# A change to a kernel

A Trainium2 kernel in raw Bass. Each change is traced through the code before it is run; then its result is given, and at the end why.

## The inputs

From the reference program:

~~~python
kernel_name = 'mk_vit_tower_cls_d1_tok_img768_r4_e5889c'
~~~

The reference program's inputs, by name, type and shape:

~~~text
x: float32 [32, 3, 128, 128]
cls_tok: float32 [1, 1, 192]
L0_tok_W_proj: float32 [192, 768]
L0_tok_b_proj: float32 [192]
L0_attn_W_Q: float32 [12, 192, 64]
L0_attn_b_Q: float32 [12, 64]
L0_attn_W_K: float32 [12, 192, 64]
L0_attn_b_K: float32 [12, 64]
L0_attn_W_V: float32 [12, 192, 64]
L0_attn_b_V: float32 [12, 64]
L0_attn_W_O: float32 [12, 64, 192]
L0_attn_b_O: float32 [192]
L0_ffn_gate_weight: float32 [8, 192]
L0_ffn_gate_bias: float32 [8]
L0_ffn_w1: float32 [8, 128, 192]
L0_ffn_w2: float32 [8, 192, 128]
L0_ffn_w3: float32 [8, 128, 192]
L0_ffn_sw1: float32 [128, 192]
L0_ffn_sw2: float32 [192, 128]
L0_ffn_sw3: float32 [128, 192]
~~~

## The kernel

This version passes the check below. Parts that the changes do not touch are left out, as marked.

~~~python
from contextlib import ExitStack
import concourse.bass as bass
from concourse import mybir
F32 = mybir.dt.float32
F32R = mybir.dt.float32r
ALU = mybir.AluOpType
ACT = mybir.ActivationFunctionType
AX_X = mybir.AxisListType.X
P = 128
HUGE = 3.0e38
IGNORE = -100000.0
LN_EPS = 1e-05
SUM_EPS = 1e-06
class Signal:
    def __init__(self, sem, per_group, before=0):
        self.sem, self.per_group, self.before = sem, per_group, before
    def at(self, g, n):
        return g * self.per_group + (self.before + n)
def vit_tower(nc, xt, w_proj, w_qkv, w_o, w_gate, w_ffn, w_2, b_heads, b_tokens, cls_rows, out):
    NG, _, KC, TG = xt.shape
    D = w_proj.shape[2]
    DR = D - P
    HP = w_o.shape[1]
    DH = 64
    HD = HP * P
    NE = w_2.shape[1]
    NR = NE - 1
    NQ = DH
    NK = NQ + 1
    IMG = TG // NQ
    NT = TG // P
    SC = 2 * NK
    NH2 = HP // 2
    VR = 64
    CB = HP
    NGRP = 4
    assert D == P + DR and DR == 64 and TG == 512 and NQ == 64
    with ExitStack() as ctx:
        def sb(name, shape, dt=F32):
            return ctx.enter_context(nc.sbuf_tensor(name, shape, dt))
        def over(base, first, name, shape, dt=F32):
            return nc.alloc_sbuf_tensor_at(name, shape, dt, offset=base + 4 * first)
        def sem(name):
            return ctx.enter_context(nc.semaphore(name))
        bank = [ctx.enter_context(nc.psum_tensor(f"bank{i}", [P, 512], F32)) for i in range(8)]
        ident = sb("ident", [P, P])
# ... lines 47 to 53 stand in the diff
        NW = w_qkv.shape[2]
        qkv_a = sb("qkv_a", [P, 2, NW], F32R)
        qkv_d = sb("qkv_d", [P, 2, NW], F32R)
        NF = w_ffn.shape[2]
        ffn_a = sb("ffn_a", [P, 2, NF], F32R)
        ffn_d = sb("ffn_d", [P, 2, NF], F32R)
        gate_a = sb("gate_a", [P, 2, NR], F32R)
        gate_d = sb("gate_d", [P, 2, NR], F32R)
        gate_raw = sb("gate_raw", [P, 2, NR])
        btok = sb("btok", [P, D + NR])
        bproj, gbias = btok[:, 0:D], btok[:, D:D + NR]
        bheads = sb("bheads", [P, 3, HP])
        bq, bk, bv = (bheads[:, n, :] for n in range(3))
        crows = sb("crows", [1, 2, D])
        c_row, bo = crows[:, 0, :], crows[:, 1, :]
# ... lines 69 to 75 stand in the diff
        h1 = sb("h1", [P, NT, D])
        xn = sb("xn", [P, NT, D])
        xa_hi = sb("xa_hi", [P, TG], F32R)
        xa_lo = sb("xa_lo", [P, TG], F32R)
        xd = sb("xd", [P, TG], F32R)
        n_q, n_v, n_pt, n_s = HP * TG, NT * HD, 2 * HP * P, 2 * 2 * HP * NK
# ... lines 82 to 87 stand in the diff
        smax = sb("smax", [P, 2, 2 * HP])
        rsum = sb("rsum", [P, 2, 2 * HP])
# ... lines 90 to 96 stand in the diff
        hid_lo = over(place_base, NE * TG, "hid_lo", [P, NE, TG], F32R)
        stats1 = sb("stats1", [P, NT, 6])
        mv1 = sb("mv1", [P, NT, 2])
        stats2 = sb("stats2", [P, NT, 6])
        mv2 = sb("mv2", [P, NT, 2])
        g_lg = sb("g_lg", [P, NT, 2 * NR])
        g_sc = sb("g_sc", [P, NT, NR])
        g_s = sb("g_s", [P, NT, NR])
# ... lines 105 to 118 left out
        vblk = silu[:].rearrange("p a t -> p (a t)")[:, 0:HP * VR].rearrange("p (j c) -> p j c", j=HP)
# ... lines 120 to 126 left out
        stage = over(place_base, n_q, "stage", [P, 3, 2, WT])
        assert 6 * WT <= n_v + n_pt
        d_cls, d_small, d_wo, d_w2, d_gate = (sem(n) for n in (
            "d_cls", "d_small", "d_wo", "d_w2", "d_gate"))
        d_first = [sem(f"d_first{i}") for i in range(KC // 2)]
        d_raw = [sem(f"d_raw{i}") for i in range(3)]
        x_loaded = sem("x_loaded")
        stored = sem("stored")
# ... lines 135 to 140 stand in the diff
        tok_done = Signal(sem("tok_done"), NT)
        h0_done = Signal(sem("h0_done"), NT)
        ln1 = Signal(sem("ln1"), 2 * NT + 1)
        rstd1 = Signal(sem("rstd1"), 1)
        xn1 = Signal(sem("xn1"), NT)
        x1_turned = Signal(sem("x1_turned"), 2)
        x1_hi = Signal(sem("x1_hi"), 2)
        x1_lo = Signal(sem("x1_lo"), 2)
# ... lines 149 to 151 left out
        s_done = Signal(sem("s_done"), 2 * NT)
        s_masked = Signal(sem("s_masked"), 2 * NT)
        s_max = Signal(sem("s_max"), NT)
        s_shifted = Signal(sem("s_shifted"), NT)
        s_exp = Signal(sem("s_exp"), NT)
        s_sum = Signal(sem("s_sum"), 2 * NT)
        p_done = Signal(sem("p_done"), NT)
        p_turned = Signal(sem("p_turned"), 2 * NT)
# ... lines 160 to 167 stand in the diff
        x2_turned = Signal(sem("x2_turned"), 2)
        x2_hi = Signal(sem("x2_hi"), 2)
        x2_lo = Signal(sem("x2_lo"), 2)
        gate_done = Signal(sem("gate_done"), 1)
        NGS = 23
        gate_step = Signal(sem("gate_step"), NGS)
        g_exp = Signal(sem("g_exp"), 1)
        cw_turned = Signal(sem("cw_turned"), 1)
# ... lines 176 to 188 left out
        y_stored = Signal(stored, 32, before=32)
        A_, D_ = slice(0, P), slice(P, D)
        RW = 384
# ... lines 192 to 203 left out
        def qkv_third(i):
            n = (i + 1) % 3
            return slice(n * WT, (n + 1) * WT)
        def wait_apart(eng, semaphore, value):
            eng.wait_ge(semaphore, value)
            eng.sem_inc(waited, 1)
# ... lines 210 to 218 left out
        def _(sp):
            def third(i, w, c):
                sp.dma_start(stage[:, i, :, :], w[:, :, c]).then_inc(d_raw[i], 16)
            def first(i):
                c = slice(2 * i, 2 * i + 2)
                sp.dma_start(wproj[:, c, :], w_proj[:, c, :]).then_inc(d_first[i], 16)
                sp.dma_start(xg[:, c, :], xt[0][:, c, :]).then_inc(d_first[i], 16)
            sp.dma_start(crows[:], cls_rows).then_inc(d_cls, 16)
            first(0)
            third(0, w_qkv, qkv_third(0))
            third(1, w_qkv, qkv_third(1))
            first(1)
            third(2, w_qkv, qkv_third(2))
# ... lines 232 to 238 stand in the diff
                third(i, w_ffn, slice(i * WT, (i + 1) * WT))
            sp.dma_start(gate_raw[:], w_gate).then_inc(d_gate, 16)
            sp.dma_start(w2_raw[:, :, 1, :], w_2).then_inc(d_w2, 16)
            sp.wait_ge(tok_done.sem, tok_done.at(0, NT))
            sp.dma_start(xg[:], xt[1]).then_inc(x_loaded, 16)
            def store_group(g, t0=0, t1=NT):
                sp.wait_ge(y_kept.sem, y_kept.at(g, 2 * t1))
                for i in range(2):
                    dst = out[bass.ds(g * IMG + 2 * t0, 2 * (t1 - t0)), 1:1 + NQ, :].rearrange(
                        "(t i) q n -> i q t n", i=2)[i]
                    sp.dma_start(dst, h1[i * NQ:(i + 1) * NQ, t0:t1, :]).then_inc(stored, 16)
            with sp.Fori(0, NG - 2) as g:
                sp.wait_ge(tok_done.sem, tok_done.at(g + 1, NT))
                sp.dma_start(xg[:], xt[bass.ds(g + 2, 1)].rearrange("a p c t -> (a p) c t")
# ... lines 253 to 255 left out
            sp.wait_ge(c_dve, 18)
            sp.dma_start(out[:, 0, :].rearrange("(a b) n -> a b n", a=1),
# ... lines 258 to 260 left out
            sp.wait_ge(stored, 32 + NG * 32 + 32 + 16)
        @block.gpsimd
        def _(pool):
            steps = [0]
            def step(ins):
                ins.then_inc(pool_step, 1)
                steps[0] += 1
                pool.wait_ge(pool_step, steps[0])
            nc.gpsimd.memset(ones[:], 1.0)
            nc.gpsimd.memset(power[:], -0.5)
            nc.gpsimd.memset(vblk, 0.0)
# ... lines 272 to 276 left out
            step(nc.gpsimd.memset(ident[:], 0.0))
            step(nc.gpsimd.affine_select(out=ident[:], in_=ident[:], compare_op=ALU.not_equal, fill=1.0,
                                         base=0, pattern=[[-1, P]], channel_multiplier=1))
            nc.gpsimd.memset(const_row[:, CB:CB + 1], 1.0)
            step(nc.gpsimd.memset(pcls[:, :, :, CB:CB + 1].rearrange("p a b c -> p (a b) c"), 1.0))
            for h in range(2):
                m = causal[h * NQ:(h + 1) * NQ, 0:NQ]
                step(nc.gpsimd.affine_select(out=m, in_=m, compare_op=ALU.is_ge, fill=IGNORE,
                                             base=0, pattern=[[-1, NQ]], channel_multiplier=1))
# ... lines 286 to 294 left out
            step(nc.gpsimd.memset(oh, 0.0))
            step(nc.gpsimd.affine_select(out=oh, in_=oh, compare_op=ALU.not_equal, fill=1.0, base=0,
                                         pattern=[[-1, NR], [0, P]], channel_multiplier=1))
            step(nc.gpsimd.affine_select(out=oh, in_=oh, compare_op=ALU.not_equal, fill=1.0, base=-32,
# ... lines 299 to 302 left out
            for i in range(3):
                c = slice(i * WT, (i + 1) * WT)
                for n, w in enumerate((ffn_a, ffn_d)):
                    pool.wait_ge(f_hi, 2 * i + n + 1)
                    nc.gpsimd.tensor_tensor(w[:, 1, c], stage[:, i, n, :], w[:, 0, c].bitcast(F32),
                                            ALU.subtract).then_inc(f_lo, 1)
            pool.wait_ge(d_gate, 16)
            for n, w in enumerate((gate_a, gate_d)):
# ... lines 311 to 316 stand in the diff
                                    ALU.subtract).then_inc(f_lo, 1)
            def hidden_low(g, c):
                pool.wait_ge(f_up.sem, f_up.at(g, c + 1))
                e = expert(c)
                nc.gpsimd.tensor_tensor(hid_lo[:, e, :], hid[:, e, :], hid_hi[:, e, :].bitcast(F32),
                                        ALU.subtract).then_inc(f_low.sem, 1)
            def group(g):
                for t in range(NT):
# ... lines 325 to 330 left out
                    nc.gpsimd.tensor_tensor(pn[:, b], pr[:, :, 0:NQ],
                                            r.unsqueeze(2).to_broadcast([P, 2 * HP, NQ]), ALU.mult)
                    nc.gpsimd.tensor_tensor(
                        pcls[:, b, :, 0:HP].rearrange("p i j -> p j i"),
                        pr[:, :, NQ].rearrange("p (j i) -> p j i", i=2),
                        r.rearrange("p (j i) -> p j i", i=2), ALU.mult).then_inc(p_done.sem, 1)
            def rstd2_of(g):
                pool.wait_ge(ln2.sem, ln2.at(g, 2 * NT + 1))
# ... lines 339 to 351 left out
            pool.wait_ge(c_act, 14)
# ... lines 353 to 362 left out
        def _(pe):
            def embed(g, tiles):
                if tiles[0] == 0:
                    pe.wait_ge(x_loaded, g * 16)
                for t in tiles:
                    for c in range(KC):
                        mm = pe.matmul(bank[4 + t][:, 0:D], xg[:, c, t * P:(t + 1) * P], wproj[:, c, :],
                                       start=(c == 0), stop=(c == KC - 1))
                    mm.then_inc(tok_done.sem, 1)
            def embed_first(i):
                pe.wait_ge(d_first[i], 32)
                for c in (2 * i, 2 * i + 1):
                    for t in range(NT):
                        mm = pe.matmul(bank[4 + t][:, 0:D], xg[:, c, t * P:(t + 1) * P], wproj[:, c, :],
                                       start=(c == 0), stop=(c == KC - 1))
                        if c == KC - 1:
                            mm.then_inc(tok_done.sem, 1)
# ... lines 380 to 392 left out
            def qkv(g, chunks):
                for n in chunks:
# ... lines 395 to 399 left out
                    if n < 2 * HP:
                        parts = split_products(xa_hi[:], xa_lo[:], xd[:], qkv_a, qkv_d,
                                               slice(n * P, (n + 1) * P))
                        for i, (x, w) in enumerate(parts):
                            if n == 0 and i in (0, 2, 3):
                                wait_tokens(g, (0, None, 1, 2)[i], x1_hi, x1_lo)
                            mm = pe.matmul(dst[:], w, x, start=(i == 0), stop=(i == 4))
                    else:
                        t, half = divmod(n - 2 * HP, 2)
                        tok = slice(t * P, (t + 1) * P)
                        c0 = 2 * HD + half * (HD // 2)
                        parts = split_products(xa_hi[:, tok], xa_lo[:, tok], xd[:, tok], qkv_a, qkv_d,
                                               slice(c0, c0 + HD // 2))
                        for i, (x, w) in enumerate(parts):
                            mm = pe.matmul(dst[:, 0:HD // 2], x, w, start=(i == 0), stop=(i == 4))
                    mm.then_inc(qkv_done.sem, 1)
            def scores(g, t):
# ... lines 417 to 422 stand in the diff
                    for i in range(2):
                        c0 = ((j % NH2) * 2 + i) * NK
                        for h in range(2):
                            hs = slice(h * DH, (h + 1) * DH)
                            mm = pe.matmul(dst[j // NH2][hs, c0:c0 + NK], q[hs, j, t, i * NQ:(i + 1) * NQ],
                                           k[hs, j, 2 * t + i, :], start=True, stop=True)
                    if j % NH2 == NH2 - 1:
                        mm.then_inc(s_done.sem, 1)
            def turn_p(g, t):
                pe.wait_ge(p_done.sem, p_done.at(g, t + 1))
# ... lines 433 to 438 stand in the diff
                                          pn[:, t % 2, 2 * jj:2 * jj + 2, :].rearrange("p i k -> p (i k)"),
                                          ident[:])
                    if half == 0:
                        for h in range(2):
                            hs = slice(h * NQ, (h + 1) * NQ)
                            for i in range(2):
                                c0 = NH2 * P + i * NQ
                                mm = pe.matmul(bank[4][h * 32:(h + 1) * 32, c0:c0 + NQ],
                                               pcls[hs, t % 2, i, :], ident[hs, hs], start=True, stop=True)
                    mm.then_inc(p_turned.sem, 1)
# ... lines 449 to 455 stand in the diff
                    for h in range(2):
                        for i in range(2):
                            ks = slice(i * NQ, (i + 1) * NQ)
                            mm = pe.matmul(bank[6 + i][h * DH:(h + 1) * DH, j * NQ:(j + 1) * NQ],
                                           v[ks, t, (2 * j + h) * DH:(2 * j + h + 1) * DH],
                                           pt[ks, t % 2, j, h * NQ:(h + 1) * NQ], start=True, stop=True)
# ... lines 462 to 472 stand in the diff
                    dst = bank[2][:, t * 2 * NR:(t + 1) * 2 * NR]
                    for i, (x, w) in enumerate(((xa_hi, gate_a), (xa_lo, gate_a), (xd, gate_d))):
                        if t == 0:
                            wait_tokens(g, i, x2_hi, x2_lo)
                        mm = pe.matmul(dst, x[:, tok], w[:].rearrange("p a e -> p (a e)"),
                                       start=(i == 0), stop=(i == 2))
                mm.then_inc(gate_done.sem, 1)
            def hidden(g, c):
# ... lines 481 to 483 left out
                for n, done in ((0, f1_done), (1, f3_done)):
# ... lines 485 to 489 left out
                    parts = split_products(xa_hi[:], xa_lo[:], xd[:], ffn_a, ffn_d, slice(c0, c0 + P))
                    for i, (x, w) in enumerate(parts):
                        mm = pe.matmul(bank[4 + 2 * n + c % 2][:], w, x, start=(i == 0), stop=(i == 4))
                    mm.then_inc(done.sem, 1)
# ... lines 494 to 501 left out
            def experts(g):
                for c in range(NE):
                    hidden(g, c)
                    if c == EARLY - 1:
                        pe.wait_ge(gate_step.sem, gate_base(g, NGS))
                        for t in range(NT):
                            mm = pe.matmul(bank[3][0:40, t * P:(t + 1) * P], cw[:, t, :], ident[:],
                                           start=True, stop=True)
                        mm.then_inc(cw_turned.sem, 1)
# ... lines 511 to 516 left out
            def down(g):
                for t in range(NT):
                    for n in range(NE):
# ... lines 520 to 526 left out
                        tok = slice(t * P, (t + 1) * P)
                        pe.matmul(y_bank(t)[:, 0:2 * D], hid_hi[:, e, tok],
                                  w2[:, e].rearrange("p a n -> p (a n)"), start=(n == 0), stop=False)
                        mm = pe.matmul(y_bank(t)[:, 0:D], hid_lo[:, e, tok], w2[:, e, 0, :],
                                       start=False, stop=(n == NE - 1))
                    mm.then_inc(y_done.sem, 1)
# ... lines 533 to 536 left out
            def class_columns(n):
                pe.matmul(bank[n][:, 0:2], c_xn[:, 0:P], ones[0:1, :], start=True, stop=True)
                pe.matmul(bank[n][:, 2:4], c_xn[:, P:2 * P], ones[0:1, :], start=True, stop=True
                          ).then_inc(c_pe, 1)
            def class_row(dst, w_a, w_d, c0):
                parts = split_products(c_a_hi[:, 0:1], c_a_lo[:, 0:1], c_d[:, 0:1], w_a, w_d,
                                       slice(c0, c0 + RW))
                for i, (x, w) in enumerate(parts):
                    mm = pe.matmul(dst[0:1, 0:RW], x, w, start=(i == 0), stop=(i == 4))
                return mm
            def turn_rows(dst, row, count):
                for n in range(count):
                    mm = pe.matmul(dst[:, 2 * n:2 * n + 2], row(n), ones[0:1, :], start=True, stop=True)
                mm.then_inc(c_pe, 1)
            def class_gate():
                for i, (x, w) in enumerate(((c_a_hi, gate_a), (c_a_lo, gate_a), (c_d, gate_d))):
                    mm = pe.matmul(bank[0][0:1, 256:256 + 2 * NR], x[:, 0:1],
                                   w[:].rearrange("p a e -> p (a e)"), start=(i == 0), stop=(i == 2))
                mm.then_inc(c_pe, 1)
            def class_ffn(n):
                if n == 0:
                    pe.wait_ge(p_kept.sem, p_kept.at(NG - 1, 2 * NT))
                if n >= 4:
                    pe.wait_ge(c_act, 7 + n - 3)
                class_row(bank[4 + n % 4], ffn_a, ffn_d, n * RW).then_inc(c_pe, 1)
# ... lines 562 to 564 left out
            def class_output():
                pe.wait_ge(c_dve, 16)
                for e in range(NE):
                    pe.matmul(bank[2][0:1, 0:2 * D], c_hid[:, 0, e:e + 1],
                              w2[:, e].rearrange("p a n -> p (a n)"), start=(e == 0), stop=False)
                    mm = pe.matmul(bank[2][0:1, 0:D], c_hid[:, 1, e:e + 1], w2[:, e, 0, :],
                                   start=False, stop=(e == NE - 1))
                mm.then_inc(c_pe, 1)
# ... lines 573 to 575 left out
            pe.wait_ge(c_act, 2)
            pe.wait_ge(c_dve, 5)
            embed_first(0)
            for n in range(2):
                for i in range(2):
                    pe.wait_ge(w_hi, 2 * n + 2)
                    pe.wait_ge(w_lo, 2 * n + 2)
                    mm = class_row(bank[2 * n + i], qkv_a, qkv_d, HD + (2 * n + i) * RW)
                if n == 1:
                    mm.then_inc(c_pe, 1)
                embed_first(n + 1)
            pe.wait_ge(c_act, 3)
            turn_rows(bank[0], lambda n: c_kv[:, n * P:(n + 1) * P], 2 * HP)
            turn(0, xn1, x1_turned, bank[2], bank[4])
# ... lines 590 to 596 stand in the diff
            pe.wait_ge(w_lo, 6)
            def attention(g):
# ... lines 599 to 606 stand in the diff
                    qkv(g, range(4, 6))
                    pe.wait_ge(c_act, 6)
                    pe.wait_ge(c_dve, 13)
                    class_gate()
                    qkv(g, range(6, 2 * HP))
                    pe.wait_ge(gate_step.sem, gate_step.at(g, 1))
                else:
                    qkv(g, range(2 * HP))
# ... lines 615 to 623 left out
                values(g, 0)
                turn_p(g, 1)
                scores(g, 3)
                project(g, 0)
                values(g, 1)
                turn_p(g, 2)
                project(g, 1)
                values(g, 2)
# ... lines 632 to 637 stand in the diff
                else:
                    embed(g + 1, [0])
                project(g, 3)
            def values_of(t):
                return range(2 * HP + 2 * t, 2 * HP + 2 * t + 2)
            with pe.Fori(0, NG - 1) as g:
                attention(g)
# ... lines 645 to 651 stand in the diff
                turn(g + 1, xn1, x1_turned, bank[4], bank[5])
                down(g)
            g = NG - 1
            attention(g)
            for n in range(2, NF // RW):
                class_ffn(n)
            turn(g, xn2, x2_turned, bank[0], bank[1])
            gate(g)
# ... lines 660 to 663 left out
        def _(act):
            def split_hi(g, turned, hi, from_a, from_d):
                act.wait_ge(turned.sem, turned.at(g, 1))
                nc.scalar.copy(xa_hi[:], from_a[:]).then_inc(hi.sem, 1)
                act.wait_ge(turned.sem, turned.at(g, 2))
                nc.scalar.copy(xd[0:DR, :], from_d[0:DR, :]).then_inc(hi.sem, 1)
            def keep_qkv(g, chunks):
                for n in chunks:
# ... lines 672 to 676 left out
                    elif n < 2 * HP:
                        ins = nc.scalar.activation(k[:, n - HP, :, 0:NQ],
                                                   src[:].rearrange("p (m c) -> p m c", c=NQ), ACT.Identity,
                                                   bias=bk[:, n - HP:n - HP + 1])
                    else:
                        if n == 2 * HP:
                            act.wait_ge(f_lo, 8)
                        t, half = divmod(n - 2 * HP, 2)
                        ins = nc.scalar.copy(v[:, t, half * (HD // 2):(half + 1) * (HD // 2)],
                                             src[:, 0:HD // 2])
                    ins.then_inc(qkv_kept.sem, 1)
            def exp(g, t):
                act.wait_ge(s_shifted.sem, s_shifted.at(g, t + 1))
                nc.scalar.activation(s[:, t % 2, :], s[:, t % 2, :], ACT.Exp).then_inc(s_exp.sem, 1)
            def keep_p(g, t):
# ... lines 692 to 704 stand in the diff
                v0 = 2 * HP
                if last(g):
                    keep_qkv(g, range(4))
                    class_hi(1, 6)
                    keep_qkv(g, range(4, 9))
                    act.wait_ge(gate_step.sem, gate_step.at(g, 2))
                    nc.scalar.activation(g_sc[0:1, 0, :], g_sc[0:1, 0, :], ACT.Exp, scale=-1.0
                                         ).then_inc(c_act, 1)
# ... lines 713 to 730 left out
            def experts(g):
                act.wait_ge(gate_step.sem, gate_base(g, 2))
                nc.scalar.activation(g_sc[:], g_sc[:], ACT.Exp, scale=-1.0).then_inc(g_exp.sem, 1)
                if last(g):
                    nc.scalar.activation(c_raw[:, :, 0, :], c_raw[:, :, 0, :], ACT.Silu).then_inc(c_act, 1)
                for c in range(NE):
# ... lines 737 to 743 left out
                    if c == EARLY - 1:
                        act.wait_ge(cw_turned.sem, cw_turned.at(g, 1))
                        nc.scalar.copy(cwt[:], bank[3][0:40, :]).then_inc(cw_hi.sem, 1)
                for n in weighed_after(NE - 1):
                    hidden_up(g, n)
            def hidden_up(g, c):
# ... lines 750 to 753 left out
                nc.scalar.copy(hid_hi[:, expert(c), :], hid[:, expert(c), :]
# ... lines 755 to 759 left out
            def class_hi(b, c_pe_step):
                act.wait_ge(c_pe, c_pe_step)
                nc.scalar.copy(c_a_hi[:], bank[b][:, 0:2]).then_inc(c_act, 1)
                nc.scalar.copy(c_d[:], bank[b][:, 2:4]).then_inc(c_act, 1)
            def expert_weights_hi(i):
                act.wait_ge(d_raw[i], 32)
                c = slice(i * WT, (i + 1) * WT)
                for n, w in enumerate((ffn_a, ffn_d)):
                    nc.scalar.copy(w[:, 0, c], stage[:, i, n, :]).then_inc(f_hi, 1)
            class_hi(0, 1)
            for i in range(3):
                act.wait_ge(d_raw[i], 16)
                for n, w in enumerate((qkv_a, qkv_d)):
                    nc.scalar.copy(w[:, 0, qkv_third(i)], stage[:, i, n, :]).then_inc(w_hi, 1)
            act.wait_ge(c_pe, 2)
            for n in range(4):
                ins = nc.scalar.copy(c_kv[:, n * RW:(n + 1) * RW], bank[n][0:1, 0:RW])
            ins.then_inc(c_act, 1)
            expert_weights_hi(0)
# ... lines 779 to 785 stand in the diff
                attention(g)
                split_hi(g, x2_turned, x2_hi, bank[0], bank[1])
                experts(g)
                split_hi(g + 1, x1_turned, x1_hi, bank[4], bank[5])
            g = NG - 1
            attention(g)
            for n in range(NF // RW):
                act.wait_ge(c_pe, 8 + n)
                nc.scalar.copy(c_ffn[:, n * RW:(n + 1) * RW], bank[4 + n % 4][0:1, 0:RW]).then_inc(c_act, 1)
# ... lines 795 to 797 left out
        def _(dve):
            def split_lo(g, hi, lo, from_a, from_d):
                dve.wait_ge(hi.sem, hi.at(g, 1))
                nc.vector.tensor_tensor(xa_lo[:], from_a[:], xa_hi[:].bitcast(F32), ALU.subtract
                                        ).then_inc(lo.sem, 1)
                dve.wait_ge(hi.sem, hi.at(g, 2))
                nc.vector.tensor_tensor(xd[DR:P, :], from_d[0:DR, :], xd[0:DR, :].bitcast(F32),
                                        ALU.subtract).then_inc(lo.sem, 1)
            def keep_h0(g, tiles):
                for t in tiles:
                    dve.wait_ge(tok_done.sem, tok_done.at(g, t + 1))
                    nc.vector.tensor_tensor(h0[:, t, :], bank[4 + t][:, 0:D], bproj, ALU.add
                                            ).then_inc(h0_done.sem, 1)
# ... lines 811 to 825 stand in the diff
                    nc.vector.bn_aggr(mv[:, t, :], stats[:, t, :]).then_inc(ln.sem, 1)
                dve.wait_ge(ln.sem, ln.at(g, 2 * NT))
                nc.vector.tensor_scalar(mv[:, :, 1], mv[:, :, 1], LN_EPS, None, ALU.add).then_inc(ln.sem, 1)
            def normalise(g, tiles, h, mv, rstd, normal):
                if tiles[0] == 0:
                    dve.wait_ge(rstd.sem, rstd.at(g, 1))
                for t in tiles:
                    m, r = mv[:, t, 0:1], mv[:, t, 1:2]
                    nc.vector.tensor_scalar(xn[:, t, :], h[:, t, :], m, r, ALU.subtract, ALU.mult
                                            ).then_inc(normal.sem, 1)
            def class_norm(row, n):
                nc.vector.bn_stats(c_stats[:], row).then_inc(c_dve, 1)
# ... lines 838 to 840 left out
                nc.vector.tensor_scalar(c_mv[:, 1:2], c_mv[:, 1:2], LN_EPS, None, ALU.add).then_inc(c_dve, 1)
                dve.wait_ge(c_pool, 1 if n == 0 else 2)
                m, r = c_mv[:, 0:1], c_mv[:, 1:2]
                nc.vector.tensor_scalar(c_xn[:, 0:P], row[:, 0:P], m, r, ALU.subtract, ALU.mult)
                nc.vector.tensor_scalar(c_xn[:, P:2 * P].rearrange("p (a b) -> p a b", a=2),
                                        row[:, P:D].unsqueeze(1).to_broadcast([1, 2, DR]), m, r,
                                        ALU.subtract, ALU.mult).then_inc(c_dve, 1)
            def masked_scores(g, t):
# ... lines 849 to 852 left out
                half_c = NH2 * SC
                for half in range(2):
                    dve.wait_ge(s_done.sem, s_done.at(g, 2 * t + half + 1))
                    nc.vector.scalar_tensor_tensor(
                        out=s[:, b, half * half_c:(half + 1) * half_c].rearrange("p (n c) -> p n c", c=NK),
                        in0=src[half][:, 0:half_c].rearrange("p (n c) -> p n c", c=NK),
                        scalar=float(DH) ** -0.5,
                        in1=causal[:].unsqueeze(1).to_broadcast([P, 2 * NH2, NK]),
# ... lines 861 to 865 left out
                nc.vector.tensor_tensor(sv, sv, smax[:, b, :].unsqueeze(2).to_broadcast([P, 2 * HP, NK]),
                                        ALU.subtract).then_inc(s_shifted.sem, 1)
            def sums(g, t):
                b = t % 2
                dve.wait_ge(s_exp.sem, s_exp.at(g, t + 1))
                nc.vector.tensor_reduce(rsum[:, b, :], s[:, b, :].rearrange("p (n c) -> p n c", c=NK),
                                        AX_X, ALU.add).then_inc(s_sum.sem, 1)
                dve.wait_ge(s_sum.sem, s_sum.at(g, 2 * t + 1))
                nc.vector.reciprocal(rsum[:, b, :], rsum[:, b, :]).then_inc(s_sum.sem, 1)
            def route(np, nt, logits, exp_done, at, between={}):
# ... lines 876 to 878 left out
                def step(ins):
                    ins.then_inc(gate_step.sem, 1)
                    done[0] += 1
                    if done[0] in between:
                        between[done[0]]()
                    dve.wait_ge(gate_step.sem, at(done[0]))
                def ranks(val, n, dst):
# ... lines 886 to 889 left out
                    step(nc.vector.tensor_tensor(eq, vi, vj, ALU.is_equal))
                    step(nc.vector.tensor_tensor(
                        eq, eq, earlier[0:np, 0:n, 0:n].unsqueeze(1).to_broadcast([np, nt, n, n]), ALU.mult))
                    step(nc.vector.tensor_tensor(cmp, cmp, eq, ALU.add))
                    step(nc.vector.tensor_reduce(dst, cmp, AX_X, ALU.add))
                step(nc.vector.tensor_copy(lg, logits))
                step(nc.vector.tensor_tensor(sc, lg[:, :, 0:NR], lg[:, :, NR:2 * NR], ALU.add))
                exp_done()
                step(nc.vector.tensor_scalar(sc, sc, 1.0, None, ALU.add))
                step(nc.vector.reciprocal(sc, sc))
                step(nc.vector.tensor_tensor(
                    ss, sc, gbias[0:np].unsqueeze(1).to_broadcast([np, nt, NR]), ALU.add))
                pairs = ss.rearrange("p t (a b) -> p t a b", b=2)
                step(nc.vector.tensor_tensor(gs, pairs[:, :, :, 0], pairs[:, :, :, 1], ALU.add))
                ranks(gs, NGRP, rank[:, :, 0:NGRP])
                step(nc.vector.tensor_scalar(gs, rank[:, :, 0:NGRP], 1.5, None, ALU.is_lt))
                step(nc.vector.tensor_tensor(pairs, pairs,
                                             gs.unsqueeze(3).to_broadcast([np, nt, NGRP, 2]), ALU.mult))
                step(nc.vector.tensor_scalar(gs, gs, 1.0, HUGE, ALU.subtract, ALU.mult))
                step(nc.vector.tensor_tensor(pairs, pairs,
                                             gs.unsqueeze(3).to_broadcast([np, nt, NGRP, 2]), ALU.add))
                ranks(ss, NR, rank)
                step(nc.vector.scalar_tensor_tensor(out=ss, in0=rank, scalar=1.5, in1=sc,
                                                    op0=ALU.is_lt, op1=ALU.mult))
                step(nc.vector.tensor_reduce(tot, ss, AX_X, ALU.add))
                step(nc.vector.tensor_scalar(tot, tot, SUM_EPS, None, ALU.add))
# ... lines 916 to 918 left out
            def weights(np, nt, ss, tot):
                for c in (0, 32):
                    ins = nc.vector.tensor_tensor(cw[0:np, 0:nt, c:c + NR], ss,
# ... lines 922 to 938 left out
            def keep_weights(g):
                dve.wait_ge(cw_turned.sem, cw_turned.at(g, 1))
                dve.wait_ge(cw_hi.sem, cw_hi.at(g, 1))
                nc.vector.tensor_tensor(cwt[32:40, :], bank[3][32:40, :], cwt[32:40, :].bitcast(F32),
                                        ALU.subtract).then_inc(cw_lo.sem, 1)
# ... lines 944 to 953 left out
            def experts(g):
                for c in range(2, NE):
                    if c == 8 and last(g):
                        dve.wait_ge(c_pe, 15)
                        nc.vector.tensor_tensor(c_out[:], bank[2][0:1, 0:D], c_h1[:], ALU.add
                                                ).then_inc(c_dve, 1)
                        dve.wait_ge(c_dve, 17)
                        nc.vector.tensor_tensor(c_out[:], bank[2][0:1, D:2 * D], c_out[:], ALU.add
# ... lines 962 to 967 left out
                    if c == 6 and last(g):
                        dve.wait_ge(c_pe, 14)
# ... lines 970 to 972 left out
                        nc.vector.tensor_tensor(c_hid[:, 1, :], cols, c_hid[:, 0, :].bitcast(F32),
                                                ALU.subtract).then_inc(c_dve, 1)
                    if not last(g):
                        if c == 3:
                            aggregate(g + 1, stats1, mv1, ln1)
                        if c in (4, 5):
                            normalise(g + 1, [c - 4], h0, mv1, rstd1, xn1)
                        if c == 7:
                            normalise(g + 1, [2, 3], h0, mv1, rstd1, xn1)
            def last_low(g):
                e = expert(NE - 1)
                dve.wait_ge(f_up.sem, f_up.at(g, NE))
                nc.vector.tensor_tensor(hid_lo[:, e, :], hid[:, e, :], hid_hi[:, e, :].bitcast(F32),
                                        ALU.subtract).then_inc(f_last.sem, 1)
            def keep_y(g):
                for t in range(NT):
                    dve.wait_ge(y_done.sem, y_done.at(g, t + 1))
                    for n in range(2):
                        nc.vector.tensor_tensor(h1[:, t, :], y_bank(t)[:, n * D:(n + 1) * D], h1[:, t, :],
                                                ALU.add).then_inc(y_kept.sem, 1)
# ... lines 993 to 998 left out
            def class_lo(b, act_step):
                dve.wait_ge(c_act, act_step)
                nc.vector.tensor_tensor(c_a_lo[:], bank[b][:, 0:2], c_a_hi[:].bitcast(F32), ALU.subtract)
                nc.vector.tensor_tensor(c_d[DR:P, :], bank[b][DR:P, 2:4], c_d[DR:P, :].bitcast(F32),
                                        ALU.subtract).then_inc(c_dve, 1)
            def weights_lo(i):
                c = qkv_third(i)
                for n, w in enumerate((qkv_a, qkv_d)):
                    dve.wait_ge(w_hi, 2 * i + n + 1)
                    nc.vector.tensor_tensor(w[:, 1, c], stage[:, i, n, :], w[:, 0, c].bitcast(F32),
                                            ALU.subtract).then_inc(w_lo, 1)
# ... lines 1010 to 1016 left out
            dve.wait_ge(c_pe, 3)
            kv = bank[0][:, 0:4 * HP].rearrange("p (j n) -> p j n", n=2)[:, :, 0]
            nc.vector.tensor_tensor(k[:, :, :, NQ], kv[:, 0:HP].unsqueeze(2).to_broadcast([P, HP, IMG]),
                                    bk.unsqueeze(2).to_broadcast([P, HP, IMG]), ALU.add
                                    ).then_inc(c_dve, 1)
            flat = vblk.rearrange("p j c -> p (j c)")
            dve.wait_ge(consts, 1)
            for h in range(2):
                hs = slice(h * DH, (h + 1) * DH)
                nc.vector.tensor_copy(flat[hs, 32 * h:32 * h + (HP - 1) * (VR + 1) + 1:VR + 1],
                                      kv[hs, HP:2 * HP])
# ... lines 1028 to 1038 stand in the diff
                normalise(g, range(NT), h1, mv2, rstd2, xn2)
                keep_h0(g + 1, [0, 1, 2])
                split_lo(g, x2_hi, x2_lo, bank[0], bank[1])
                gating(g)
                experts(g)
                last_low(g)
                split_lo(g + 1, x1_hi, x1_lo, bank[4], bank[5])
                keep_y(g)
            g = NG - 1
            dve.wait_ge(c_pe, 5)
            nc.vector.tensor_tensor(c_h1[:], bank[0][0:1, 0:D], c_row, ALU.add).then_inc(c_dve, 1)
# ... lines 1050 to 1052 left out
            dve.wait_ge(c_pe, 7)
            n, ss, tot = route(1, 1, bank[0][0:1, 256:256 + 2 * NR].rearrange("p (t c) -> p t c", t=1),
                               lambda: dve.wait_ge(c_act, 7), lambda n: gate_step.at(g, n))
# ... lines 1056 to 1060 left out
            normalise(g, range(NT), h1, mv2, rstd2, xn2)
# ... lines 1062 to 1066 left out
def kernel(x, cls_tok, L0_tok_W_proj, L0_tok_b_proj, L0_attn_W_Q, L0_attn_b_Q, L0_attn_W_K, L0_attn_b_K,
# ... lines 1068 to 1075 left out
    D = L0_tok_W_proj.shape[0]
# ... lines 1077 to 1092 left out
    arrays = {
# ... lines 1094 to 1096 left out
        "w_o": chunks(np.asarray(L0_attn_W_O).reshape(nh * dh, D)),
# ... lines 1098 to 1111 left out
~~~

## The check

Each version is built for the chip and then run in the instruction-level simulator with its race detector on. The run must end, and the outputs must be finite and agree with the reference within bounds. A version can fail by a data race, a semaphore race, a deadlock, NaN or inf, wrong values, a read of memory that it has not written, or a refusal by the build. The simulator fills memory that was never written with NaN and refuses most reads of bytes that still belong to an earlier tile.

## Change 1, to the kernel above

~~~diff
--- before.py
+++ after.py
@@ -47,7 +47,9 @@
         causal = sb("causal", [P, NK])
         onehot = sb("onehot", [40, NR, P], F32R)
         wproj = sb("wproj", [P, KC, D])
-        wo = sb("wo", [P, HP, D])
+        wo_base = nc.sbuf_base
+        wo = sb("wo", [P, HP, 2, D], F32R)
+        wo_raw = over(wo_base, 0, "wo_raw", [P, HP, 2, D])
         w2_base = nc.sbuf_base
         w2 = sb("w2", [P, NE, 2, D], F32R)
         w2_raw = over(w2_base, 0, "w2_raw", [P, NE, 2, D])
@@ -69,7 +71,7 @@
         ones = sb("ones", [P, 2])
         power = sb("power", [P, NT])
         const_row = sb("const_row", [1, VR])
-        vw = sb("vw", [VR, D])
+        vw = sb("vw", [P, 2, D], F32R)
         earlier = sb("earlier", [P, NR, NR])
         xg = sb("xg", [P, KC, TG])
         h0 = sb("h0", [P, NT, D])
@@ -82,6 +84,8 @@
         place_base = nc.sbuf_base
         sb("place", [P, max(n_q + n_v + n_pt + n_s, 2 * NE * TG)])
         q = over(place_base, 0, "q", [P, HP, NT, P])
+        z_hi = over(place_base, 0, "z_hi", [P, HP, NT, P], F32R)
+        z_lo = sb("z_lo", [P, HP, NT, P], F32R)
         k = sb("k", [P, HP, IMG, NK])
         v = over(place_base, n_q, "v", [P, NT, HD])
         s = over(place_base, n_q + n_v + n_pt, "s", [P, 2, 2 * HP * NK])
@@ -90,7 +94,7 @@
         pn = sb("pn", [P, 2, 2 * HP, NQ])
         pcls = sb("pcls", [P, 2, 2, 32])
         pt = over(place_base, n_q + n_v, "pt", [P, 2, HP, P])
-        pct = sb("pct", [VR, NT, P])
+        pct = sb("pct", [P, NT, P], F32R)
         silu = sb("silu", [P, 2, TG])
         hid = over(place_base, NE * TG, "hid", [P, NE, TG])
         hid_hi = over(place_base, 0, "hid_hi", [P, NE, TG], F32R)
@@ -135,6 +139,7 @@
         consts = sem("consts")
         waited = sem("waited")
         pool_step = sem("pool_step")
+        vw_low = sem("vw_low")
         w_hi, w_lo = sem("w_hi"), sem("w_lo")
         f_hi, f_lo = sem("f_hi"), sem("f_lo")
         c_pe, c_act, c_dve, c_pool = sem("c_pe"), sem("c_act"), sem("c_dve"), sem("c_pool")
@@ -160,8 +165,10 @@
         p_kept = Signal(sem("p_kept"), 2 * NT)
         z_done = Signal(sem("z_done"), 2 * NT)
         z_kept = Signal(sem("z_kept"), 2 * NT)
+        z_low = Signal(sem("z_low"), 2 * NT)
+        pc_low = Signal(sem("pc_low"), NT)
         wo_done = Signal(sem("wo_done"), NT)
-        h1_done = Signal(sem("h1_done"), NT)
+        h1_done = Signal(sem("h1_done"), 2 * NT)
         ln2 = Signal(sem("ln2"), 2 * NT + 1)
         rstd2 = Signal(sem("rstd2"), 1)
         xn2 = Signal(sem("xn2"), NT)
@@ -232,7 +239,7 @@
             first(2)
             sp.dma_start(btok[:], b_tokens.to_broadcast([P, D + NR])).then_inc(d_small, 16)
             sp.dma_start(bheads[:], b_heads).then_inc(d_small, 16)
-            sp.dma_start(wo[:], w_o).then_inc(d_wo, 16)
+            sp.dma_start(wo_raw[:, :, 1, :], w_o).then_inc(d_wo, 16)
             for i in range(3):
                 sp.wait_ge(w_hi, 2 * (i + 1))
                 sp.wait_ge(w_lo, 2 * (i + 1))
@@ -311,6 +318,10 @@
                 step(nc.gpsimd.tensor_copy(w[:, 0, :], gate_raw[:, n, :]))
                 nc.gpsimd.tensor_tensor(w[:, 1, :], gate_raw[:, n, :], w[:, 0, :].bitcast(F32),
                                         ALU.subtract).then_inc(f_lo, 1)
+            pool.wait_ge(c_pe, 4)
+            step(nc.gpsimd.tensor_copy(wo[:, :, 0, :], wo_raw[:, :, 1, :]))
+            nc.gpsimd.tensor_tensor(wo[:, :, 1, :], wo_raw[:, :, 1, :], wo[:, :, 0, :].bitcast(F32),
+                                    ALU.subtract).then_inc(f_lo, 1)
             pool.wait_ge(d_w2, 16)
             step(nc.gpsimd.tensor_copy(w2[:, :, 0, :], w2_raw[:, :, 1, :]))
             nc.gpsimd.tensor_tensor(w2[:, :, 1, :], w2_raw[:, :, 1, :], w2[:, :, 0, :].bitcast(F32),
@@ -417,6 +428,7 @@
                 dst = (bank[2], bank[3])
                 if t == 0:
                     wait_apart(pe, qkv_kept.sem, qkv_kept.at(g, 2 * HP))
+                    wait_apart(pe, vw_low, 2)
                 for j in range(HP):
                     if t >= 1 and j % NH2 == 0:
                         wait_apart(pe, s_masked.sem, s_masked.at(g, 2 * (t - 1) + j // NH2 + 1))
@@ -433,6 +445,8 @@
                 for half in range(2):
                     if t >= 1:
                         pe.wait_ge(p_kept.sem, p_kept.at(g, 2 * (t - 1) + half + 1))
+                    if t >= 1 and half == 0:
+                        pe.wait_ge(pc_low.sem, pc_low.at(g, t))
                     for j in range(NH2):
                         jj = half * NH2 + j
                         mm = pe.transpose(bank[4 + half][:, j * P:(j + 1) * P],
@@ -449,7 +463,7 @@
             def values(g, t):
                 wait_apart(pe, qkv_kept.sem, qkv_kept.at(g, 2 * HP + 2 * t + 2))
                 if t >= 1:
-                    wait_apart(pe, z_kept.sem, z_kept.at(g, 2 * t))
+                    wait_apart(pe, z_low.sem, z_low.at(g, 2 * t))
                 for j in range(HP):
                     if j % NH2 == 0:
                         wait_apart(pe, p_kept.sem, p_kept.at(g, 2 * t + j // NH2 + 1))
@@ -462,11 +476,14 @@
                             if j == HP - 1 and h == 1:
                                 mm.then_inc(z_done.sem, 1)
             def project(g, t):
-                pe.wait_ge(z_kept.sem, z_kept.at(g, 2 * t + 2))
+                pe.wait_ge(z_low.sem, z_low.at(g, 2 * t + 2))
                 for j in range(HP):
-                    pe.matmul(bank[t][:, 0:D], q[:, j, t, :], wo[:, j, :], start=(j == 0), stop=False)
-                pe.matmul(bank[t][:, 0:D], pct[:, t, :], vw[:], start=False, stop=True
-                          ).then_inc(wo_done.sem, 1)
+                    pe.matmul(bank[t][:, 0:2 * D], z_hi[:, j, t, :], wo[:, j].rearrange("p a n -> p (a n)"),
+                              start=(j == 0), stop=False)
+                    pe.matmul(bank[t][:, 0:D], z_lo[:, j, t, :], wo[:, j, 0, :], start=False, stop=False)
+                pe.wait_ge(pc_low.sem, pc_low.at(g, t + 1))
+                pe.matmul(bank[t][:, 0:2 * D], pct[:, t, :], vw[:].rearrange("p a n -> p (a n)"),
+                          start=False, stop=True).then_inc(wo_done.sem, 1)
             def gate(g):
                 for t in range(NT):
                     tok = slice(t * P, (t + 1) * P)
@@ -590,7 +607,7 @@
             pe.wait_ge(d_wo, 16)
             pe.wait_ge(c_dve, 7)
             for j in range(HP):
-                pe.matmul(bank[3][0:VR, 0:D], vblk[:, j, :], wo[:, j, :], start=(j == 0), stop=False)
+                pe.matmul(bank[3][0:VR, 0:D], vblk[:, j, :], wo_raw[:, j, 1, :], start=(j == 0), stop=False)
             pe.matmul(bank[3][0:VR, 0:D], const_row[:], bo, start=False, stop=True).then_inc(c_pe, 1)
             pe.wait_ge(consts, 2)
             pe.wait_ge(w_hi, 6)
@@ -599,8 +616,10 @@
                 if last(g):
                     qkv(g, range(1))
                     pe.wait_ge(y_kept.sem, y_kept.at(g, 0))
-                    pe.matmul(bank[0][0:1, 0:D], ones[0:VR, 0:1], vw[:], start=True, stop=True
-                              ).then_inc(c_pe, 1)
+                    for n in range(2):
+                        mm = pe.matmul(bank[0][0:1, 0:D], ones[0:VR, 0:1], vw[0:VR, n, :].bitcast(F32),
+                                       start=(n == 0), stop=(n == 1))
+                    mm.then_inc(c_pe, 1)
                     qkv(g, range(1, 4))
                     pe.wait_ge(c_dve, 12)
                     class_columns(1)
@@ -632,6 +651,7 @@
                 turn_p(g, 3)
                 project(g, 2)
                 values(g, 3)
+                pe.wait_ge(pc_low.sem, pc_low.at(g, NT))
                 if last(g):
                     class_ffn(0)
                     class_ffn(1)
@@ -645,7 +665,7 @@
                 embed(g + 1, [1, 2])
                 turn(g, xn2, x2_turned, bank[0], bank[1])
                 embed(g + 1, [3])
-                pe.wait_ge(f_lo, 9)
+                pe.wait_ge(f_lo, 10)
                 gate(g)
                 experts(g)
                 pe.wait_ge(silu_done.sem, silu_done.at(g, NE))
@@ -692,13 +712,13 @@
                 for half in range(2):
                     act.wait_ge(p_turned.sem, p_turned.at(g, 2 * t + half + 1))
                     if half == 0:
-                        nc.scalar.copy(pct[:, t, :], bank[4][0:VR, NH2 * P:(NH2 + 1) * P])
+                        nc.scalar.copy(pct[0:VR, t, :], bank[4][0:VR, NH2 * P:(NH2 + 1) * P])
                     nc.scalar.copy(pt[:, t % 2, half * NH2:(half + 1) * NH2, :].rearrange("p j c -> p (j c)"),
                                    bank[4 + half][:, 0:NH2 * P]).then_inc(p_kept.sem, 1)
             def keep_z(g, t):
                 for i in range(2):
                     act.wait_ge(z_done.sem, z_done.at(g, 2 * t + i + 1))
-                    nc.scalar.copy(q[:, :, t, i * NQ:(i + 1) * NQ],
+                    nc.scalar.copy(z_hi[:, :, t, i * NQ:(i + 1) * NQ],
                                    bank[6 + i][:, 0:HP * NQ].rearrange("p (j c) -> p j c", c=NQ)
                                    ).then_inc(z_kept.sem, 1)
             def attention(g):
@@ -779,7 +799,8 @@
             expert_weights_hi(1)
             split_hi(0, x1_turned, x1_hi, bank[2], bank[4])
             act.wait_ge(c_pe, 4)
-            nc.scalar.copy(vw[:], bank[3][0:VR, 0:D]).then_inc(c_act, 1)
+            nc.scalar.copy(vw[0:VR, 0, :], bank[3][0:VR, 0:D])
+            nc.scalar.copy(vw[VR:P, 0, :], bank[3][0:VR, 0:D]).then_inc(c_act, 1)
             expert_weights_hi(2)
             act.wait_ge(d_small, 32)
             with act.Fori(0, NG - 1) as g:
@@ -811,15 +832,29 @@
                 for t in tiles:
                     dve.wait_ge(h0_done.sem, h0_done.at(g, t + 1))
                     nc.vector.bn_stats(stats1[:, t, :], h0[:, t, :]).then_inc(ln1.sem, 1)
-            def keep_h1(g):
-                for t in range(NT):
-                    dve.wait_ge(wo_done.sem, wo_done.at(g, t + 1))
-                    if t == 0:
-                        dve.wait_ge(y_stored.sem, y_stored.at(g, 0))
-                    nc.vector.tensor_tensor(h1[:, t, :], bank[t][:, 0:D], h0[:, t, :], ALU.add
-                                            ).then_inc(h1_done.sem, 1)
-                    dve.wait_ge(h1_done.sem, h1_done.at(g, t + 1))
-                    nc.vector.bn_stats(stats2[:, t, :], h1[:, t, :]).then_inc(ln2.sem, 1)
+            def keep_h1(g, t):
+                dve.wait_ge(wo_done.sem, wo_done.at(g, t + 1))
+                if t == 0:
+                    dve.wait_ge(y_stored.sem, y_stored.at(g, 0))
+                nc.vector.tensor_tensor(h1[:, t, :], bank[t][:, 0:D], h0[:, t, :], ALU.add
+                                        ).then_inc(h1_done.sem, 1)
+                dve.wait_ge(h1_done.sem, h1_done.at(g, 2 * t + 1))
+                nc.vector.tensor_tensor(h1[:, t, :], bank[t][:, D:2 * D], h1[:, t, :], ALU.add
+                                        ).then_inc(h1_done.sem, 1)
+                dve.wait_ge(h1_done.sem, h1_done.at(g, 2 * t + 2))
+                nc.vector.bn_stats(stats2[:, t, :], h1[:, t, :]).then_inc(ln2.sem, 1)
+            def low_z(g, t):
+                for i in range(2):
+                    dve.wait_ge(z_kept.sem, z_kept.at(g, 2 * t + i + 1))
+                    img = slice(i * NQ, (i + 1) * NQ)
+                    nc.vector.tensor_tensor(z_lo[:, :, t, img],
+                                            bank[6 + i][:, 0:HP * NQ].rearrange("p (j c) -> p j c", c=NQ),
+                                            z_hi[:, :, t, img].bitcast(F32), ALU.subtract
+                                            ).then_inc(z_low.sem, 1)
+            def low_pc(g, t):
+                dve.wait_ge(p_kept.sem, p_kept.at(g, 2 * t + 1))
+                nc.vector.tensor_tensor(pct[VR:P, t, :], bank[4][0:VR, NH2 * P:(NH2 + 1) * P],
+                                        pct[0:VR, t, :].bitcast(F32), ALU.subtract).then_inc(pc_low.sem, 1)
             def aggregate(g, stats, mv, ln):
                 wait_apart(dve, ln.sem, ln.at(g, NT))
                 for t in range(NT):
@@ -1028,11 +1063,22 @@
             nc.vector.tensor_copy(vblk[:, :, CB], bv).then_inc(c_dve, 1)
             normalise(0, range(NT), h0, mv1, rstd1, xn1)
             split_lo(0, x1_hi, x1_lo, bank[2], bank[4])
+            dve.wait_ge(c_act, 4)
+            for h in range(2):
+                nc.vector.tensor_tensor(vw[h * VR:(h + 1) * VR, 1, :], bank[3][0:VR, 0:D],
+                                        vw[0:VR, 0, :].bitcast(F32), ALU.subtract).then_inc(vw_low, 1)
             def attention(g):
                 for t in range(NT):
                     masked_scores(g, t)
                     sums(g, t)
-                keep_h1(g)
+                    if t == 2:
+                        low_pc(g, 0)
+                        low_z(g, 0)
+                for t in range(1, NT):
+                    low_pc(g, t)
+                    low_z(g, t)
+                    keep_h1(g, t - 1)
+                keep_h1(g, NT - 1)
                 aggregate(g, stats2, mv2, ln2)
             with dve.Fori(0, NG - 1) as g:
                 attention(g)
~~~

### Trace

1. Hunks in order.
- `wo` becomes `[P, HP, 2, D]` F32R, with `wo_raw` over the same bytes.
- `vw` goes from `[VR, D]` to `[P, 2, D]` F32R.
- `z_hi` is laid over `q`, and a new `z_lo` `[P, HP, NT, P]` is allocated.
- `pct` goes to 128 partitions, F32R.
- Semaphores `vw_low`, `z_low` and `pc_low` are new, and `h1_done` goes to `2 * NT`.
- The `w_o` DMA lands in `wo_raw[:, :, 1, :]`.
- Pool splits `wo` after `c_pe` 4, with one more `f_lo`.
- `scores` waits on `vw_low`, `turn_p` on `pc_low`, `values` and `project` on `z_low`.
- `project` writes `bank[t][:, 0:2 * D]`.
- The class row sums two `vw` halves, and the wait before `gate` goes to `f_lo` 10.
- ACT writes `pct[0:VR]`, `z_hi` and both halves of `vw`.
- DVE gets `low_z`, `low_pc`, the `vw` low part and a per-tile `keep_h1`.

2. Sizes from the code. `TG == 512`, so NT = 4 and IMG = 8. DR = 64, so D = 192. `turn_rows` takes `2 * HP` blocks of 128 from `c_kv`, which holds 4 * RW = 1536 columns, so HP = 6 and HD = 768. One-hot rows 32 to 39 give NR = 8 and NE = 9. `first(0..2)` gives KC = 6. `class_ffn` with `c_pe` 8 + n and the next wait at 14 gives NF / RW = 6, so NF = 2304. Three thirds of WT cover both `w_qkv` and `w_ffn`, and `qkv_third` and the K/V column offsets give NW = 2304.

3. Count check on `f_lo`. Experts 3 * 2 = 6, gate 2, `wo` 1, `w2` 1, total 10. `pe.wait_ge(f_lo, 10)` matches. ACT's `act.wait_ge(f_lo, 8)` still means experts and gate, and the experts' part is what frees `stage`. Closed.

4. Who orders `wo` before the first `project(0, 0)`? That call precedes the `f_lo` 10 wait. Pool writes `wo` in program order before `group(0)`, and PE's `turn_p(0, 0)` waits on `p_done` 1 from `group(0)`. Each Q7 core works its instructions in order and an instruction completes only when all eight signal, as the Trainium skill's GPSIMD page says, so the `wo` writes have landed. Pool's overwrite of `wo_raw` waits for `c_pe` 4, the increment of the matmul chain that reads `wo_raw`. The subtract in place reads and writes the same element, and its other input was completed by `step`. Closed.

5. `low_pc` and bank 4. ACT copies `pct[0:VR, t]` and then `pt`, which increments `p_kept` to 2t+1. DVE waits for that, then reads bank 4. PE writes bank 4 again in `turn_p(t+1)` after `pc_low` t+1, or in `embed` / `class_ffn` after `pc_low` NT. Values: t = 0 gives 1, t = 2 gives 3, t = 3 gives 4. The two readers of the bank do not overlap. Closed by `pe.wait_ge(pc_low.sem, pc_low.at(g, NT))`.

6. `low_z`. `z_kept` 2t+i+1 precedes each read of bank 6 + i, and `values(t)` waits `z_low` 2t before rewriting banks 6 and 7. Could DVE hang at `low_z(g, 0)`, placed before `masked_scores(g, 3)`? PE issues `values(g, 0)` ahead of `scores(g, 3)`, so z_done comes. ACT's place for `keep_z(g, 0)` against `exp(g, 3)` lies in lines 713 to 730, which are left out, so no failure is shown there. `turn_p(g, 1)` needs `low_pc(g, 0)`, which stands after `sums(g, 2)` and before `masked_scores(g, 3)`, so that order is sound.

7. `project`. Columns 0:384 of one 512-column bank. `start` only at j = 0, and the first matmul covers all 384 columns, so later partial writes add. `bank[2]` and `bank[3]` are reused for t = 2, 3 after `z_low` 6 and 8, and DVE passed `masked_scores(g, 3)` before those. All operands are F32R, written as F32R. `pct` rows 64 to 127 are written by `low_pc`, and `vw` rows 64 to 127 by ACT's second copy and DVE's h = 1, guarded by `vw_low` 2. The `h1_done` values 2t+1, 2t+2 match 8 per group.

8. Space. Growth is `wo` 4608, `vw` 768, `z_lo` 6 * 4 * 128 * 4 = 12288; `pct` is unchanged per partition. That is 17664 bytes, not small, so the printed allocations are added per partition.
- `ident` 512, `causal` 260, `onehot` 4096, `wproj` 4608, `wo` 9216, `w2` 13824: 32516.
- `qkv_a`, `qkv_d`, `ffn_a`, `ffn_d` at 18432 each: 73728, running 106244.
- Three gate tensors 192, `btok` 800, `bheads` 72, `crows` 1536: 108844.
- `ones` 8, `power` 16, `const_row` 256, `vw` 1536, `earlier` 256: 110916.
- `xg` 12288, `h0`, `h1`, `xn` 9216, `xa_hi`, `xa_lo`, `xd` 6144: 138564.
- `place`: max(3072 + 3072 + 1536 + 1560, 9216) = 9240 words, 36960 bytes: 175524.
- `z_lo` 12288, `k` 6 * 8 * 65 * 4 = 12480: 200292.
- `smax`, `rsum` 192, `pn` 6144, `pcls` 512, `pct` 2048, `silu` 4096: 213284.
- `stats1` to `g_s` 768: 214052.

9. Against the limit. The Trainium skill's SBUF page gives 224 KiB active per partition and about 208 KiB after the DMA-descriptor scratch, which is 212992 bytes. The printed sum passes it by 1060 bytes. Lines 105 to 118 are left out and can only add: `cw`, `cwt` (512 words) and the ranking tensors have to live somewhere, unless laid over others. Before the change the same printed sum is 214052 - 17664 = 196388, which leaves about 16 KB for the unseen tensors, consistent with a passing build. If the scratch were not reserved, the limit would be 229376 and the kernel would fit; the printed lines do not settle that.

10. Weighing. The ordering places all close: `wo` through pool order and `p_done`, bank 4 through `pc_low`, banks 6 and 7 through `z_low`, and `vw` through `vw_low`. What remains is the allocation, which does not depend on any schedule and would be met at the build, before any run. The `z_lo` allocation of 12288 bytes carries the total past 208 KiB, so the forecast is a refusal for lack of space.

Verdict before the run: the build refuses it (chance of passing: 30 in 100).

### Result

The version passed the check.

## Why change 1 passed

A near version failed with a data race:

~~~text
PsumBankConflict: PSUM bank conflict (core 0): PE WRITE(bank3) and the earlier DVE READ(bank3) both use PSUM bank 3, partitions 0-31, and nothing orders them: the earlier instruction is DVE instruction #40 and engine PE is only synchronized with DVE instructions through #38.
Prior Instruction I-2578 : DVE TensorTensor out=[dt.float32r@vw_set+24768:[[384, 64], [1, 192]]] in=[dt.float32@bank3_set:[[512, 64], [1, 192]], dt.float32@vw_set:[[384, 64], [1, 192]]] op=AluOpType.subtract 
[cut]
~~~

From that version to this one:

~~~diff
--- before.py
+++ after.py
@@ -140,4 +140,5 @@
         waited = sem("waited")
         pool_step = sem("pool_step")
+        vw_low = sem("vw_low")
         w_hi, w_lo = sem("w_hi"), sem("w_lo")
         f_hi, f_lo = sem("f_hi"), sem("f_lo")
@@ -428,4 +429,5 @@
                 if t == 0:
                     wait_apart(pe, qkv_kept.sem, qkv_kept.at(g, 2 * HP))
+                    wait_apart(pe, vw_low, 2)
                 for j in range(HP):
                     if t >= 1 and j % NH2 == 0:
@@ -444,4 +446,6 @@
                     if t >= 1:
                         pe.wait_ge(p_kept.sem, p_kept.at(g, 2 * (t - 1) + half + 1))
+                    if t >= 1 and half == 0:
+                        pe.wait_ge(pc_low.sem, pc_low.at(g, t))
                     for j in range(NH2):
                         jj = half * NH2 + j
@@ -648,4 +652,5 @@
                 project(g, 2)
                 values(g, 3)
+                pe.wait_ge(pc_low.sem, pc_low.at(g, NT))
                 if last(g):
                     class_ffn(0)
@@ -1062,5 +1067,5 @@
             for h in range(2):
                 nc.vector.tensor_tensor(vw[h * VR:(h + 1) * VR, 1, :], bank[3][0:VR, 0:D],
-                                        vw[0:VR, 0, :].bitcast(F32), ALU.subtract)
+                                        vw[0:VR, 0, :].bitcast(F32), ALU.subtract).then_inc(vw_low, 1)
             def attention(g):
                 for t in range(NT):
~~~

The easiest place to break was PSUM, where DVE now reads results (the `vw` product, the class columns of `pct` and z) that only ACT read before. The near version's message names one such pair: DVE instruction #40, the subtract into `vw` reading bank 3, against a PE write to bank 3, with PE synchronized with DVE only through #38. The later PE instruction's line is cut from the message; it is likely the first `scores` write to `bank[3]`.

In the passing version each of the two `vw` subtracts carries `.then_inc(vw_low, 1)`, and `scores` at t = 0 has `wait_apart(pe, vw_low, 2)` before any write to `dst = (bank[2], bank[3])`. The same wait puts both `vw` low halves ahead of `project`.

The rule is in the message and in the Trainium skill's PSUM page: two engines on one bank and quadrant must be ordered.

The other lines that differ order bank 4 in the same way. `pe.wait_ge(pc_low.sem, pc_low.at(g, t))` precedes the next transpose into bank 4, and `pc_low.at(g, NT)` precedes `embed` or `class_ffn`. The near run stopped at bank 3, so what happens without those two is not run. Banks 6 and 7 are held by the `z_low` waits in `values` and, for the writes after the last `values`, in `project`.

On a chip. No chip run of this version is shown, and a pass in the simulator leaves that open.

The trace in hindsight. Step 9 went wrong, and step 10 rested on it: "The printed sum passes it by 1060 bytes." The sum itself recounts to 214052 bytes, but the limit was assumed. The SBUF page gives 224 KiB active and about 208 KiB once a DMA-descriptor scratch is set aside, and no printed line shows this build setting that scratch aside. The step said that the lines do not settle it, yet the forecast took the smaller limit. The build accepted an allocation of at least 214052 bytes, so 212992 bytes was not the limit that applied; the run does not show what the limit is. The step's remark that the earlier total was "consistent with a passing build" could not tell the two limits apart.

Step 7 closed the `vw` guard in half a line, "guarded by `vw_low` 2", for the data only. It did not name the bank 3 read against the first `scores` write, which is likely the pair the near run failed on. Steps 5 and 6 closed banks 4, 6 and 7 correctly.

To carry over. When a change lets a second engine read a PSUM bank, find the wait that orders that read before the next PE write to the same bank, including setup reads made before the loop.
